# A change to a kernel

A Trainium2 kernel in raw Bass. Each change is traced through the code before it is run; then its result is given, and at the end why.

## The inputs

From the reference program:

~~~python
kernel_name = 'mk_metaformer_d2_conv_nhwc256_r4_b4b6c2'
~~~

The reference program's inputs, by name, type and shape:

~~~text
x: float32 [4, 16, 16, 64]
L0_conv_in_w: float32 [64, 64]
L0_conv_in_b: float32 [64]
L0_conv_out_w: float32 [64, 64]
L0_conv_out_b: float32 [64]
L0_conv_off_w: float32 [64, 144]
L0_conv_off_b: float32 [144]
L0_conv_mask_w: float32 [64, 72]
L0_conv_mask_b: float32 [72]
L0_conv_dw_k: float32 [64, 1, 3, 3]
L0_conv_bn_g: float32 [64]
L0_conv_bn_b: float32 [64]
L0_conv_bn_m: float32 [64]
L0_conv_bn_v: float32 [64]
L0_ffn_gate_w: float32 [64, 8]
L0_ffn_gate_b: float32 [8]
L0_ffn_W1: float32 [8, 64, 128]
L0_ffn_b1: float32 [8, 128]
L0_ffn_W2: float32 [8, 128, 64]
L0_ffn_b2: float32 [8, 64]
L1_conv_w_init: float32 [1, 1, 64, 64]
L1_conv_b_init: float32 [64]
L1_conv_w_off: float32 [4, 3, 3, 16, 18]
L1_conv_b_off: float32 [4, 18]
L1_conv_w_dw: float32 [4, 3, 3, 1, 144]
L1_conv_b_dw: float32 [4, 144]
L1_conv_w_pw: float32 [4, 1, 1, 144, 16]
L1_conv_b_pw: float32 [4, 16]
L1_ffn_gate_w: float32 [64, 8]
L1_ffn_gate_b: float32 [8]
L1_ffn_w1: float32 [8, 64, 256]
L1_ffn_b1: float32 [8, 256]
L1_ffn_w2: float32 [8, 256, 64]
L1_ffn_b2: float32 [8, 64]
~~~

## The kernel

This version passes the check below. Parts that the changes do not touch are left out, as marked.

~~~python
from contextlib import ExitStack
import concourse.bass as bass
# ... lines 3 to 8 stand in the diff
AX = mybir.AxisListType
B, H, W, C = 4, 16, 16, 64
P = 128
J = B * H * W // P
HC = J
K = 9
G0, C0 = 8, 8
G1, C1 = 4, 16
GP0, GP1 = G0 * K, G1 * K
E, F0, F1 = 8, 128, 256
T = B * H * W
CAP = -(-5 * B * H * W // (4 * E))
SLOTS = E * CAP
ST_N = SLOTS // P
QE = CAP // ST_N
# ... lines 24 to 26 left out
D0, D1 = 2 * WIN0 + 1, 3
N0, N1 = 2 * R0 + 1, 2 * R1 + 1
# ... lines 29 to 34 stand in the diff
        t, off = t[0], t[1] + off
    pitch = 1
    for s in t.shape[1:]:
        pitch *= s
    return bass.AP(tensor=t, offset=p0 * pitch + off,
                   ap=[[dims[0][0] * pitch, dims[0][1]]] + [list(d) for d in dims[1:]])
def program(nc, a, out):
    ctx = ExitStack()
    with ctx:
        def sb(name, *shape, dt=F32):
            return ctx.enter_context(nc.sbuf_tensor(name, list(shape), dt))
        sems = {}
        def sem(name):
            if name not in sems:
                sems[name] = ctx.enter_context(nc.semaphore(name))
            return sems[name]
# ... lines 51 to 54 left out
        slots_in = nc.dram_tensor("slots_in", [SLOTS + T, C], F32)
        slots_out = nc.dram_tensor("slots_out", [SLOTS, C], F32)
# ... lines 57 to 62 stand in the diff
        x3 = x1
        xn = sb("xn", P, J, 2, C)
        xT = sb("xT", C + 1, J, P)
# ... lines 66 to 70 left out
        ident = sb("ident", P, P)
        tri = sb("tri", P, P)
        img = sb("img", P, J, C)
# ... lines 74 to 81 left out
        flagf = sb("flagf", P, 4)
        flagi = sb("flagi", 1, 4, dt=I32)
        w_in = sb("w_in", C + 1, C)
        w_out = sb("w_out", C + 1, C)
        w_om = sb("w_om", P, 3 * GP0)
        b_om = sb("b_om", P, 3 * GP0)
        w_dc = sb("w_dc", P, K + 4)
        bn = sb("bn", P, 8)
# ... lines 90 to 96 stand in the diff
        b_of = sb("b_of", 72, 1)
        w_dp = sb("w_dp", P, 5, K + C1 + 1)
# ... lines 99 to 101 left out
        b_pw = sb("b_pw", C, 1)
        b_cv = sb("b_cv", C, 1)
# ... lines 104 to 110 stand in the diff
        t2 = sb("t2", P, J, E)
        oh1 = sb("oh1", P, J, E)
        oh2 = sb("oh2", P, J, E)
        ex = sb("ex", P, J, E)
        cw = sb("cw", P, J, E)
        m1 = sb("m1", P, J)
# ... lines 117 to 123 stand in the diff
        posf = sb("posf", P, J)
        lost = sb("lost", P, J)
        wtok = sb("wtok", P, J)
# ... lines 127 to 143 left out
        ring = sb("ring", P, 5120)
# ... lines 145 to 154 left out
        def bigv(off, *dims, p=P):
            return V(big, 0, off, [[1, p], *dims])
# ... lines 157 to 159 left out
        AW = 0
        NA = J * G0 * N0 * N0
        AW = TY + D0 * J * GP0
# ... lines 163 to 168 left out
        XS, XST = 0, ST_N * C
        HS = XST + SLOTS
# ... lines 171 to 176 stand in the diff
            py, px = divmod(2 * kt, 3)
            dy, dx = divmod(d, 3)
# ... lines 179 to 185 left out
        def _(sp):
            def load(dst, name, s="wts"):
                sp.dma_start(dst, a[name]).then_inc(sem(s), 16)
            sp.dma_start(x0[:, :, :], a["x"].rearrange("b (r q) w c -> (b r q w) c", r=H)
                         .rearrange("(p j) c -> p j c", j=J)).then_inc(sem("x_in"), 16)
            for hf in range(2):
                sp.dma_start(w_dc[C * hf:C * hf + C, :], a["dc"]).then_inc(sem("w_conv0"), 16)
            load(w_in[:, :], "w_in", "w_proj0")
            for hf in range(2):
                sp.dma_start(w_om[C * hf:C * hf + C, :], a["om"]).then_inc(sem("w_offm"), 16)
            sp.dma_start(b_om[:, :], V2(a["omb"], [[0, P], [1, 3 * GP0]])).then_inc(sem("w_offm"), 16)
            sp.wait_ge(sem("zero_set"), 1)
            for pad, reach in ((pad0, R0), (pad1, R1)):
                n = B * (H + 2 * reach) * (W + 2 * reach) * C // P
                sp.dma_start(V2(pad, [[n, P], [1, n]]), zero[:, 0:n]).then_inc(sem("pad_zeroed"), 16)
# ... lines 201 to 212 left out
            sp.dma_start(w_dp[:, 0:4, :], a["w_dp_a"].rearrange("(t q) n -> q t n", t=4)).then_inc(sem("w_dp"), 16)
# ... lines 214 to 217 left out
            sp.dma_start(w_21[:, :, :], a["w_21"].rearrange("(t q) n -> q t n", q=P)).then_inc(sem("w_ffn1"), 16)
            load(b_21[:, :], "b_21", "w_ffn1")
            def image_out(pad, reach, ready, stored):
                wd = W + 2 * reach
                sp.wait_ge(sem(ready), 1)
# ... lines 223 to 230 stand in the diff
                size = (HC + 2 * reach) * C
                sp.wait_ge(sem(stored), 16 * B)
                for b in range(B):
                    for h in range(2):
                        src = V2(pad, [[wd * C, H], [wd * C, n], [1, size]],
                                 off=(b * (H + 2 * reach) * wd + HC * h) * C)
                        dst = V(big, 32 * b + h, 0, [[2, H], [size, n], [1, size]])
                        sp.dma_start(dst, src).then_inc(sem(arrived), 16)
            def general_loads(tag):
                wd = W + 2 * RB
                flag = sp.value_load(flagi[0:1, tag:tag + 1], min_val=0, max_val=1)
                with sp.If(flag > 0):
# ... lines 243 to 245 left out
                    sp.wait_ge(sem(f"wide_zero{tag}"), 16)
                    for b in range(B):
                        dst = V2(wide, [[wd * C, H], [HC * C, 2], [1, HC * C]],
                                 off=((b * (H + 2 * RB) + RB) * wd + RB) * C)
                        sp.dma_start(dst, img[32 * b:32 * b + 32, :, :]).then_inc(sem(f"wide_img{tag}"), 16)
                    sp.wait_ge(sem(f"wide_img{tag}"), 16 * B)
                    with sp.Fori(1, NB + 1) as i:
                        sp.wait_ge(sem(f"fslab_used{tag}"), i)
                        for b in range(B):
                            rows = wide.ap()[b, bass.ds(i - 1, H), :, :].rearrange("r w c -> r (w c)")
# ... lines 256 to 261 left out
            sp.wait_ge(sem("pad_zeroed"), 32)
            image_out(pad0, R0, "img0", "pad0_stored")
            slabs_in(pad0, R0, "pad0_stored", "slab0")
            sp.wait_ge(sem("flag0"), 1)
            general_loads(0)
            sp.wait_ge(sem("img1"), 1)
            image_out(pad1, R1, "img1", "pad1_stored")
            slabs_in(pad1, R1, "pad1_stored", "slab1")
            sp.wait_ge(sem("flag1"), 1)
            general_loads(1)
            sp.wait_ge(sem("scattered"), 16 * J)
            sp.dma_start(bigv(XS, [1, ST_N * C]), V2(slots_in, [[ST_N * C, P], [1, ST_N * C]])
                         ).then_inc(sem("slots_loaded"), 16)
            sp.wait_ge(sem("ys"), 1)
# ... lines 276 to 278 left out
            sp.dma_start(out.rearrange("b r w c -> (b r w) c").rearrange("(p j) c -> p j c", j=J),
                         x0[:, :, :]).then_inc(sem("stored"), 16)
            sp.wait_ge(sem("stored"), 16)
        @block.gpsimd
        def _(pool):
            gp = nc.gpsimd
            n = [0]
            def step(ins):
                n[0] += 1
                ins.then_inc(sem("pool_step"), 1)
                pool.wait_ge(sem("pool_step"), n[0])
            gp.memset(mhalf[:, :], -0.5).then_inc(sem("mhalf"), 1)
            gp.memset(V(cpad, 0, 0, [[1, P], [1, 2 * NP0]]), 0.0).then_inc(sem("cpad_zero"), 1)
            step(gp.memset(ident[:, :], 0.0))
            gp.affine_select(out=ident[:, :], in_=ident[:, :], compare_op=ALU.not_equal, fill=1.0, base=0,
                             pattern=[[-1, P]], channel_multiplier=1).then_inc(sem("ident"), 1)
            gp.memset(zero[:, :], 0.0).then_inc(sem("zero_set"), 1)
            def inv_std(k, eps):
                pool.wait_ge(sem("mhalf"), 1)
                pool.wait_ge(sem("var"), k)
                gp.tensor_tensor(rstd[:, :], veps[:, :], mhalf[:, :], ALU.pow).then_inc(sem("rstd"), 1)
            inv_std(1, 0)
            pool.wait_ge(sem("bnv"), 1)
            gp.tensor_tensor(bn[:, 1:2], bn[:, 0:1], mhalf[:, 0:1], ALU.pow).then_inc(sem("bnr"), 1)
# ... lines 303 to 305 left out
            gp.memset(bigv(AW, [1, NA]), 0.0).then_inc(sem("A_zero"), 1)
# ... lines 307 to 319 left out
            for i, w in enumerate(order):
                if i >= 2:
                    pool.wait_ge(sem("acc0"), PE_COUNT(order[i - 2]))
                wy, wx = divmod(w, N0)
                gp.tensor_tensor(V(ring, 0, 2304 + 512 * (i % 2), [[1, P], [C0, J * G0], [1, C0]]),
# ... lines 325 to 330 stand in the diff
            gp.iota(e4[:, :], [[1, G1]], base=0, channel_multiplier=0,
                    allow_small_or_imprecise_dtypes=True).then_inc(sem("pidx"), 1)
            gp.iota(trash[:, :], [[1, J]], base=SLOTS, channel_multiplier=J,
# ... lines 334 to 345 left out
            gp.tensor_tensor(two[:, :], ident[:, 0:C], ident[:, C:P], ALU.add).then_inc(sem("two"), 1)
            gp.memset(big1e4[:, 0, :], 1.0e4)
            gp.memset(big1e4[:, 1, :], -1.0e4)
            gp.memset(big1e4[:, 2, :], 0.0).then_inc(sem("limits"), 1)
# ... lines 350 to 358 left out
            for kt in range(5):
                rows = P if kt < 4 else C
                gp.tensor_tensor(V(w_pb, 0, kt * C, [[1, rows], [C1, G1], [1, C1]]),
                                 V(w_dp, 0, kt * 26 + K, [[1, rows], [0, G1], [1, C1]]),
                                 V(gsel, 0, 0, [[1, rows], [1, G1], [0, C1]]), ALU.mult).then_inc(sem("w_pb"), 1)
            pool.wait_ge(sem("w_pb"), 5)
            for kt in range(5):
                rows = P if kt < 4 else C
# ... lines 367 to 370 left out
            gp.memset(bigv(ST, [1, 5 * STN]), 0.0).then_inc(sem("st_zero"), 1)
            pool.wait_ge(sem("slab1"), 128)
            pool.wait_ge(sem("pairs"), 9)
            for kt in range(5):
                for d in POOL_D:
                    k = kt * len(POOL_D) + POOL_D.index(d)
                    if k >= 3:
                        pool.wait_ge(sem("pool_pr1_used"), k - 2)
                    sample_product(gp, k % 3, kt, d).then_inc(sem("pool_pr1"), 1)
# ... lines 380 to 393 left out
        def _(act):
            sc = nc.scalar
            def copy_T(k, src_bank, m=C):
# ... lines 397 to 399 left out
                sc.copy(xT[0:m, :, :], bank(src_bank, 0, m, [1, J * P])).then_inc(sem("xT"), 1)
            def gate_exp(k):
                act.wait_ge(sem("gate_in"), k)
                sc.activation(ex[:, :, :], lgw[:, :, :], ACT.Exp).then_inc(sem("gate_ex"), 1)
            copy_T(1, 0)
            act.wait_ge(sem("img0_ps"), 1)
            sc.copy(img[:, :, :], bank(2, 0, P, [1, 512])).then_inc(sem("img0"), 1)
# ... lines 407 to 413 left out
            for k in range(D0):
                if k:
                    act.wait_ge(sem("tentx"), k)
                sc.activation(abx[:, :], ox[:, :], ACT.Abs, bias=cval[:, k:k + 1]).then_inc(sem("abx"), 1)
# ... lines 418 to 420 left out
                if k == 0:
                    act.wait_ge(sem("mask_in"), 1)
                    sc.activation(ml[:, :], ml[:, :], ACT.Exp).then_inc(sem("mask_e"), 1)
# ... lines 424 to 440 stand in the diff
            act.wait_ge(sem("w_of"), 48)
            act.wait_ge(sem("offT_ps"), 1)
            sc.activation(offT, bank(0, 0, 72, [1, 1024]), ACT.Identity, bias=b_of[:, 0:1]
                          ).then_inc(sem("offT"), 1)
            act.wait_ge(sem("st_zero"), 1)
            for kt in range(5):
                rows = P if kt < 4 else C
# ... lines 448 to 455 left out
            sc.activation(convT[0:C, :], bank(4, 0, C, [1, 1024]), ACT.Identity, bias=b_cv[:, 0:1]
# ... lines 457 to 464 stand in the diff
                if n % 2 == 0:
                    act.wait_ge(sem("h1_ps"), n + 1)
                    w = min(3, 2 * E - 3 * n) * CAP
                    sc.activation(bigv(HS + n * 3 * CAP, [1, w]), bank(n, 0, P, [1, w]), ACT.Relu
                                  ).then_inc(sem("h1_act"), 1)
        @block.tensor
        def _(pe):
            mm, tr = nc.tensor.matmul, nc.tensor.transpose
            def xn_transposes(k, first_bank=0):
                pe.wait_ge(sem("xn"), k)
                pe.wait_ge(sem("ident"), 1)
# ... lines 476 to 484 left out
            pe.wait_ge(sem("ident"), 1)
# ... lines 486 to 488 left out
            pe.wait_ge(sem("xT"), 1)
# ... lines 490 to 501 left out
            for w in PE_ORDER:
# ... lines 503 to 506 left out
                src = (V(ring, 0, 2304 + 512 * (i % 2), [[1, P], [1, 512]]) if who == "pool" else
# ... lines 508 to 511 left out
            pe.wait_ge(sem("off_max"), 1)
            tr(bank(2, 0, 1, [1, P]), flagf[:, 0:1], ident[:, :]).then_inc(sem("off_maxT"), 1)
            pe.wait_ge(sem("o_tok"), 1)
            for j in range(J):
                last = tr(bank(j // 4, 0, C, [1, P], off=(j % 4) * P), o_tok[:, j, :], ident[:, :])
            last.then_inc(sem("xT_ps"), 1)
# ... lines 518 to 558 stand in the diff
            project(w_i1[:, 0, :], 2, C, "img1_ps")
            for n in range(2):
                last = mm(bank(4 + n, 0, P, [1, 512]), w_i1[:, :, :], xT[:, 4 * n:4 * n + 4, :], start=True, stop=True)
# ... lines 562 to 579 left out
            pe.wait_ge(sem("off_max"), 2)
            tr(bank(6, 0, 1, [1, P]), flagf[:, 1:2], ident[:, :]).then_inc(sem("off_maxT"), 1)
            pe.wait_ge(sem("w_pb"), 5)
            for kt in range(5):
                rows = P if kt < 4 else C
# ... lines 585 to 588 left out
            for kt in range(5):
                rows = TAPS(kt) * C
# ... lines 591 to 616 left out
            pe.wait_ge(sem("xT"), 5)
            pe.wait_ge(sem("w_ffn1"), 64)
            project(w_g1[:, :], 4, E, "gate_ps", slot=E)
# ... lines 620 to 633 stand in the diff
            last.then_inc(sem("xs_ps"), 1)
# ... lines 635 to 642 left out
            for e in range(E):
# ... lines 644 to 647 left out
                for f in range(2):
                    last = mm(bank((6, 0, 1)[e // 3], 0, C, [1, CAP], off=(e % 3) * CAP), w_21[:, 2 * e + f, :],
                              bigv(HS + (2 * e + f) * CAP, [1, CAP]), start=(f == 0), stop=(f == 1),
                              skip_group_check=True)
# ... lines 652 to 659 left out
        def _(dve):
            v = nc.vector
            n = [0]
            def step(ins):
# ... lines 664 to 686 stand in the diff
                v.tensor_scalar(flagi[0:1, tag:tag + 1], flagf[0:1, 2:3], limit, None, op).then_inc(sem(f"flag{tag}"), 1)
                dve.wait_ge(sem(f"flag{tag}"), 1)
            v.memset(xT[C:C + 1, :, :], 1.0).then_inc(sem("ones_row"), 1)
# ... lines 690 to 695 left out
            dve.wait_ge(sem("xT"), 1)
            for hf in range(2):
                for b in range(2):
                    last = v.tensor_copy(V(cpad, C * hf, b * NP0 + W + 2 + 1, [[1, C], [1, J], [W + 2, H], [HC, 2]]),
                                         bank(0, C * hf, C * hf + C, [P, J], [2, H], [1, 2],
                                              off=32 * (2 * hf + b)))
            step(last)
            n_dw = 15 * (W + 2) + W
            for tap in range(K):
                ky, kx = divmod(tap, 3)
                src = V(cpad, 0, ky * (W + 2) + kx, [[1, P], [NP0, 2], [1, n_dw]])
                dst = V(dwc, 0, 0, [[1, P], [H * (W + 2), 2], [1, n_dw]])
# ... lines 708 to 711 left out
                else:
                    v.scalar_tensor_tensor(dst, src, w_dc[:, tap:tap + 1], dst, ALU.mult, ALU.add).then_inc(sem("dwc"), 1)
# ... lines 714 to 716 left out
            v.tensor_tensor(bn[:, 3:4], w_dc[:, K + 1:K + 2], bn[:, 4:5], ALU.subtract).then_inc(sem("bn"), 1)
# ... lines 718 to 726 left out
            v.tensor_tensor(V(ml, 0, 0, [[1, P], [K, J * G0], [1, K]]), V(ml, 0, 0, [[1, P], [K, J * G0], [1, K]]),
                            V(m64, 0, 0, [[1, P], [1, J * G0], [0, K]]), ALU.subtract).then_inc(sem("mask_in"), 1)
# ... lines 729 to 732 left out
            v.tensor_reduce(flagf[:, 0:1], fy[:, 0:GP0 * J], AX.X, ALU.max).then_inc(sem("off_max"), 1)
# ... lines 734 to 745 left out
            for c in range(D0 * D0):
                dy, dx = divmod(c, D0)
                if c % 2:
                    dve.wait_ge(sem("poolw"), c // 2 + 1)
                    src = V(ring, 0, 576 * ((c // 2) % 2), [[1, P], [K, J * G0], [3, 3], [1, 3]])
                else:
# ... lines 752 to 754 left out
                    src = V(ring, 0, 1152, [[1, P], [K, J * G0], [3, 3], [1, 3]])
                dst = bigv(AW + dx * N0 + dy, [N0 * N0, J * G0], [N0, 3], [1, 3])
# ... lines 757 to 794 left out
            def tent_loop(tag, width, xs, ys, prepare, consume):
# ... lines 796 to 807 left out
                dve.sem_inc(sem(f"fslab_used{tag}"), 1)
                with dve.Fori(1, NB + 1) as i:
# ... lines 810 to 824 left out
                    dve.sem_inc(sem(f"fslab_used{tag}"), 1)
# ... lines 826 to 845 left out
            v.tensor_tensor(o_tok[:, :, :].rearrange("p j (g c) -> p (j g) c", c=C0),
                            V(ring, 0, 3328, [[1, P], [C0, J * G0], [1, C0]]),
# ... lines 848 to 854 stand in the diff
                return V(t, 0, 0, [[1, P], [1, J], [0, E]])
            def first_of_max(src, m, dst):
                step(v.tensor_reduce(m[:, :], je(src), AX.X, ALU.max))
                step(v.tensor_tensor(je(t1), je(src), bc(m), ALU.is_equal))
# ... lines 859 to 873 stand in the diff
            layernorm(2, x1, 1e-5, 1)
            dve.wait_ge(sem("gate_ps"), 1)
            step(v.tensor_copy(je(lg), bank(4, 0, P, [E, J], [1, E])))
            first_of_max(lg, m1, oh1)
            v.tensor_tensor(je(lgw), je(lg), bc(m1), ALU.subtract).then_inc(sem("gate_in"), 1)
            step(v.tensor_scalar(je(t2), je(oh1), -BIGV, None, ALU.mult))
            step(v.tensor_tensor(je(t2), je(lg), je(t2), ALU.add))
            first_of_max(t2, m2, oh2)
            step(v.tensor_tensor(je(oh1), je(oh1), je(oh2), ALU.add))
            dve.wait_ge(sem("gate_ex"), 1)
# ... lines 884 to 891 stand in the diff
            step(v.tensor_scalar(pidx[:, 3:4], pidx[:, 0:1], 4, 3, ALU.logical_shift_right, ALU.bitwise_and))
            step(v.tensor_copy(pf[:, :], pidx[:, :]))
            step(v.tensor_scalar(pf[:, 1:2], pf[:, 1:2], float(HC), None, ALU.mult))
            v.tensor_scalar(gsel[:, :], e4[:, :], pf[:, 3:4], None, ALU.is_equal).then_inc(sem("gsel"), 1)
# ... lines 896 to 906 stand in the diff
                for b in range(B):
                    last = v.tensor_copy(
                        V(cpad1, C * hf, b * NP0 + (W + 2) * (1 - hf) + 1, [[1, C], [1, J], [W + 2, H], [HC, 2]]),
# ... lines 910 to 916 stand in the diff
            step(v.tensor_scalar(val1[:, :], loc1[:, :], W - 1.0, None, ALU.is_lt))
            step(v.tensor_scalar(loc1[:, :], loc1[:, :], 0.0, W - 1.0, ALU.max, ALU.min))
            v.tensor_tensor(u1[:, :], loc1[:, :], base1[:, :], ALU.subtract).then_inc(sem("off1"), 1)
            dve.wait_ge(sem("off1"), 1)
            step(v.tensor_reduce(flagf[:, 1:2], u1[:, :], AX.X, ALU.max, apply_absolute_value=True))
            v.tensor_copy(flagf[:, 3:4], flagf[:, 1:2]).then_inc(sem("off_max"), 1)
# ... lines 923 to 929 left out
            for d in range(9):
                dy, dx = divmod(d, 3)
                v.tensor_tensor(bigv(AD + d * J * GP1, [GP1, J], [1, GP1]),
                                bigv(T1 + dy * NT + GP1, [2 * GP1, J], [1, GP1]),
                                bigv(T1 + dx * NT, [2 * GP1, J], [1, GP1]), ALU.mult).then_inc(sem("pairs"), 1)
            dve.wait_ge(sem("pairs"), 9)
            flag_finish(1, 6, 1.0, ALU.is_gt)
# ... lines 937 to 943 stand in the diff
                            for g in range(G1):
                                o = c0 + g * K + (t if c0 == 0 else 3 * t)
                                vw = V(u1, 0, o, [[1, P], [2 * GP1, J], [3 if c0 == 0 else 1, 3]])
                                v.tensor_scalar(vw, vw, float(t - 1), None, ALU.add).then_inc(sem("general_prep1"), 1)
                    dve.wait_ge(sem("general_prep1"), 24)
                    for c0, dst in ((0, ox), (GP1, oy)):
                        v.tensor_copy(V(dst, 0, 0, [[1, P], [GP1, J], [1, GP1]]),
                                      V(u1, 0, c0, [[1, P], [2 * GP1, J], [1, GP1]])).then_inc(sem("general_prep1"), 1)
# ... lines 952 to 957 left out
                def consume1(istep, slab):
                    istep(v.tensor_tensor(fx[:, 0:J * GP1], fx[:, 0:J * GP1], ml[:, 0:J * GP1], ALU.mult))
                    for p in range(K):
                        istep(v.tensor_tensor(V(ring, 0, 3072, [[1, P], [C1, J * G1], [1, C1]]),
                                              slab.rearrange("p (g c) -> p g c", c=C1),
                                              V(fx, 0, p, [[1, P], [K, J * G1], [0, C1]]), ALU.mult))
# ... lines 964 to 970 stand in the diff
                m = [0]
# ... lines 972 to 977 left out
                for kt in range(5):
# ... lines 979 to 983 left out
                    for i, (who, d) in enumerate(REST):
# ... lines 985 to 987 left out
                        else:
                            k = kt * len(POOL_D) + POOL_D.index(d)
                            dve.wait_ge(sem("pool_pr1"), k + 1)
                            add = v.tensor_tensor(smp, smp, rv(k % 3, kt), ALU.add)
                        if who == "pool":
                            add.then_inc(sem("pool_pr1_used"), 1)
                            dve.wait_ge(sem("pool_pr1_used"), k + 1)
                        else:
                            sstep(add)
                    dve.sem_inc(sem("sampled"), 1)
# ... lines 998 to 1000 left out
            for b in range(B):
                v.tensor_copy(V(convT_of, C, b * H * W, [[1, C], [1, (H - 1) * W]]),
                                     bank(4, C, P, [1, (H - 1) * W], off=b * H * W + W)).then_inc(sem("convT_up"), 1)
            v.memset(V(convT_of, C, (H - 1) * W, [[1, C], [H * W, B], [1, W]]), 0.0).then_inc(sem("convT_up"), 1)
# ... lines 1005 to 1010 left out
            v.tensor_tensor(je(lgw), je(lg), bc(m1), ALU.subtract).then_inc(sem("gate_in"), 1)
# ... lines 1012 to 1014 left out
            v.tensor_tensor(cum[:, J - 1, :], cum[:, J - 2, :], oh1[:, J - 1, :], ALU.add).then_inc(sem("tot"), 1)
            dve.wait_ge(sem("before"), 1)
# ... lines 1017 to 1027 left out
            step(v.tensor_scalar(lost[:, :], lost[:, :], -1.0, 1.0, ALU.mult, ALU.add))
            dve.wait_ge(sem("gate_ex"), 2)
# ... lines 1030 to 1036 stand in the diff
                          ).then_inc(sem("xsT2"), 1)
            for nb in range(HB):
                if nb % 2:
                    dve.wait_ge(sem("h1_ps"), nb + 1)
# ... lines 1041 to 1059 stand in the diff
                if op is None:
                    step(v.tensor_tensor(nmask[:, :], ys, ys, ALU.not_equal))
                else:
                    step(v.tensor_scalar(nmask[:, :], ys, limit, None, op))
                step(v.copy_predicated(ys, nmask[:, :], V(big1e4, 0, col, [[1, P], [0, J * C]])))
            v.tensor_tensor(x0[:, :, :], x3[:, :, :], ysum[:, :, :], ALU.add).then_inc(sem("x4"), 1)
def V2(t, dims, off=0):
    if isinstance(t, bass.AP):
        return bass.AP(tensor=t.tensor, offset=t.offset + off, ap=[list(d) for d in dims])
    return bass.AP(tensor=t, offset=off, ap=[list(d) for d in dims])
def OWNER(w):
    return ("pool", "sum", "dve", "pool", "sum", "pool", "sum")[w % 7]
# ... lines 1072 to 1088 stand in the diff
    import concourse.bacc as _bacc
    from concourse.bass_utils import run_bass_kernel_spmd as _run
    i = {k: np.asarray(v) for k, v in inputs.items()}
    def rows(*parts):
        return np.concatenate(parts, axis=0)
    om = i["L0_conv_off_w"].reshape(C, GP0, 2).transpose(0, 2, 1).reshape(C, 2 * GP0)
    omb = i["L0_conv_off_b"].reshape(GP0, 2).transpose(1, 0).reshape(2 * GP0)
# ... lines 1096 to 1101 left out
    data = {
# ... lines 1103 to 1105 left out
        "w_in": rows(i["L0_conv_in_w"], i["L0_conv_in_b"][None]),
        "om": np.concatenate([om, i["L0_conv_mask_w"]], axis=1),
        "omb": np.concatenate([omb, i["L0_conv_mask_b"]]),
        "w_out": rows(i["L0_conv_out_w"], i["L0_conv_out_b"][None]),
# ... lines 1110 to 1116 stand in the diff
        "w_dp_a": w_dp[:4 * P], "w_dp_b": w_dp[4 * P:],
        "b_pw": i["L1_conv_b_pw"].reshape(C, 1),
# ... lines 1119 to 1129 stand in the diff
    out = nc.dram_tensor("out_0_dram", (B, H, W, C), F32, kind="ExternalOutput").ap()
    program(nc, aps, out)
    r = _run(nc, [arrays], core_ids=[0])
    return r.results[0]["out_0_dram"]
~~~

## The check

Each version is built for the chip and then run in the instruction-level simulator with its race detector on. The run must end, and the outputs must be finite and agree with the reference within bounds. A version can fail by a data race, a semaphore race, a deadlock, NaN or inf, wrong values, a read of memory that it has not written, or a refusal by the build. The simulator fills memory that was never written with NaN and refuses most reads of bytes that still belong to an earlier tile.

## Change 1, to the kernel above

~~~diff
--- before.py
+++ after.py
@@ -3,6 +3,7 @@
 from concourse import mybir
 F32 = mybir.dt.float32
 I32 = mybir.dt.int32
+BF16 = mybir.dt.bfloat16
 U32 = mybir.dt.uint32
 ALU = mybir.AluOpType
 ACT = mybir.ActivationFunctionType
@@ -29,6 +30,7 @@
 HB = -(-2 * E // 3)
 RB = 15
 NB = 2 * RB + 1
+NPART = 3
 BIGV = 3.4028234663852886e38
 def V(t, p0, off, dims):
     if isinstance(t, tuple):
@@ -57,6 +59,8 @@
         ps = ctx.enter_context(nc.psum_tensor("ps", [P, 8, 512], F32))
         def bank(i, p0, p1, *dims, off=0):
             return V(ps, p0, 512 * i + off, [[1, p1 - p0], *dims])
+        def cwT_bank(j0=0, nj=J):
+            return ps[0:NPART * E, 7, :].bitcast(BF16)[:, j0 * P:(j0 + nj) * P]
         x0 = sb("x0", P, J, C)
         x1 = sb("x1", P, J, C)
         x2 = sb("x2", P, J, C)
@@ -90,7 +94,9 @@
         w_g0 = sb("w_g0", C + 1, E)
         w_10 = sb("w_10", C + 1, E * F0)
         w_20 = sb("w_20", F0, E * C)
-        b_20 = sb("b_20", E, C)
+        b_20 = sb("b_20", NPART * E, C)
+        b_rest = sb("b_rest", NPART * E, C)
+        b_parts = sb("b_parts", NPART * E, NPART, C, dt=BF16)
         w_i1 = sb("w_i1", C + 1, 2, C)
         w_of = sb("w_of", P, 2, 54)
         w_ob = sb("w_ob", P, 2, 3, 72)
@@ -104,7 +110,7 @@
         w_g1 = sb("w_g1", C + 1, E)
         w_11 = sb("w_11", C + 1, E * F1)
         w_21 = sb("w_21", P, 2 * E, C)
-        b_21 = sb("b_21", E, C)
+        b_21 = sb("b_21", C, E)
         lg = sb("lg", P, J, E)
         lgw = sb("lgw", P, J, E)
         t1 = sb("t1", P, J, E)
@@ -117,7 +123,12 @@
         m2 = sb("m2", P, J)
         den = sb("den", P, J)
         cum = sb("cum", P, J, E)
-        cwT = sb("cwT", E, J, P)
+        cw_parts = sb("cw_parts", P, J, NPART, E, dt=BF16)
+        cw_rest = sb("cw_rest", P, J, E)
+        cwT = sb("cwT", NPART * E, J, P, dt=BF16)
+        ident_bf = sb("ident_bf", P, P, dt=BF16)
+        pick = sb("pick", NPART * E, E, P, dt=BF16)
+        pick8 = sb("pick8", NPART * E, E)
         ysum = sb("ysum", P, J, C)
         trash = sb("trash", P, J)
         slot = sb("slot", P, J)
@@ -171,6 +182,7 @@
         YT = HS + 2 * E * CAP
         YS = YT + SLOTS
         YG = YS + ST_N * C
+        Y0 = E * 512
         assert ST + 5 * STN <= BIG, ST + 5 * STN
         block = ctx.enter_context(nc.Block())
         def sample_product(eng, slot, kt, d):
@@ -223,8 +235,7 @@
                 for b in range(B):
                     dst = V2(pad, [[wd * C, H], [HC * C, 2], [1, HC * C]],
                              off=((b * (H + 2 * reach) + reach) * wd + reach) * C)
-                    sp.dma_start(dst, V(img, 32 * b, 0, [[2, H], [1, 2], [1, HC * C]])
-                                 if False else img[32 * b:32 * b + 32, :, :]).then_inc(sem(stored), 16)
+                    sp.dma_start(dst, img[32 * b:32 * b + 32, :, :]).then_inc(sem(stored), 16)
             def slabs_in(pad, reach, stored, arrived):
                 wd = W + 2 * reach
                 n = 2 * reach + 1
@@ -325,6 +336,17 @@
                                  bigv(wy * SLAB0 + wx * C, [C0, J * G0], [1, C0]),
                                  bigv(AW + wx * N0 + wy, [N0 * N0, J * G0], [0, C0]),
                                  ALU.mult).then_inc(sem("pool_pr0"), 1)
+            gp.tensor_copy(ident_bf[:, :], ident[:, :]).then_inc(sem("ident_bf"), 1)
+            n_pe = NPART * E
+            step(gp.tensor_tensor(pick8[:, :], ident[0:n_pe, 0:E], ident[0:n_pe, E:2 * E], ALU.add))
+            step(gp.tensor_tensor(pick8[:, :], pick8[:, :], ident[0:n_pe, 2 * E:3 * E], ALU.add))
+            gp.tensor_copy(pick[:, :, :], V(pick8, 0, 0, [[1, n_pe], [1, E], [0, P]])).then_inc(sem("pick"), 1)
+            pool.wait_ge(sem("w_ffn0"), 64)
+            step(gp.tensor_copy(b_parts[:, 0, :], b_20[:, :]))
+            step(gp.tensor_tensor(b_rest[:, :], b_20[:, :], b_parts[:, 0, :], ALU.subtract))
+            step(gp.tensor_copy(b_parts[:, 1, :], b_rest[:, :]))
+            step(gp.tensor_tensor(b_rest[:, :], b_rest[:, :], b_parts[:, 1, :], ALU.subtract))
+            gp.tensor_copy(b_parts[:, 2, :], b_rest[:, :]).then_inc(sem("b_parts"), 1)
             inv_std(2, 0)
             gp.memset(V(cpad1, 0, 0, [[1, P], [1, B * NP0]]), 0.0).then_inc(sem("cpad1_zero"), 1)
             gp.iota(pidx[:, 0:1], [[0, 1]], base=0, channel_multiplier=1).then_inc(sem("pidx"), 1)
@@ -424,17 +446,20 @@
             copy_T(2, 0)
             copy_T(3, 0)
             gate_exp(1)
-            for hf in range(2):
-                for e in range(E):
-                    i = hf * E + e
-                    act.wait_ge(sem("h0_ps"), i + 1)
-                    if hf == 1 and e == 0:
-                        act.wait_ge(sem("y0_ps"), 4)
-                    sc.activation(bigv(e * 512, [1, 512]), bank(i % 2, 0, F0, [1, 512]), ACT.Gelu
-                                  ).then_inc(sem("h0"), 1)
-                if hf == 0:
+            for u in range(2 * E):
+                act.wait_ge(sem("h0_ps"), u + 1)
+                if u >= E:
+                    act.wait_ge(sem("y0_ps"), u - E + 1)
+                sc.activation(bigv((u % E) * 512, [1, 512]), bank(u % 2, 0, F0, [1, 512]), ACT.Gelu
+                              ).then_inc(sem("h0"), 1)
+                if u == AHEAD - 1:
                     act.wait_ge(sem("cwT_ps"), 1)
-                    sc.copy(cwT[:, :, :], bank(6, 0, E, [1, J * P])).then_inc(sem("cwT"), 1)
+                    sc.copy(cwT[:, :, :], cwT_bank()).then_inc(sem("cwT"), 1)
+                if u == E + AHEAD_Y:
+                    act.wait_ge(sem("y0_ps"), E)
+                    sc.copy(bigv(Y0, [1, 512], p=C), bank(4, 0, C, [1, 512])).then_inc(sem("yT0"), 1)
+            act.wait_ge(sem("y0_ps"), 2 * E)
+            sc.copy(bigv(Y0 + 512, [1, 512], p=C), bank(5, 0, C, [1, 512])).then_inc(sem("yT0"), 1)
             copy_T(4, 0)
             act.wait_ge(sem("img1_ps"), 1)
             sc.copy(img[:, :, :], bank(2, 0, P, [1, 512])).then_inc(sem("img1"), 1)
@@ -457,8 +482,6 @@
                           ).then_inc(sem("convT"), 1)
             copy_T(5, 0)
             gate_exp(2)
-            act.wait_ge(sem("cwT_ps"), 2)
-            sc.copy(cwT[:, :, :], bank(6, 0, E, [1, J * P])).then_inc(sem("cwT"), 1)
             act.wait_ge(sem("xs_ps"), 1)
             sc.copy(bigv(XST, [1, 1024], p=C), bank(0, 0, C, [1, 1024])).then_inc(sem("xsT"), 1)
             for n in range(HB):
@@ -518,41 +541,59 @@
             pe.wait_ge(sem("xT"), 2)
             pe.wait_ge(sem("w_o0"), 16)
             project(w_out[:, :], 2, C, "x1_ps")
-            def experts(tag, n, w1, w2, b2, k):
-                for hf in range(2):
-                    for f in range(n):
-                        i = hf * n + f
-                        if i >= 2:
-                            pe.wait_ge(sem(f"h{tag}"), i - 1)
-                        mm(bank(i % 2, 0, P, [1, 512]), w1[:, P * f:P * f + P],
-                           xT[:, 4 * hf:4 * hf + 4, :], start=True, stop=True).then_inc(sem(f"h{tag}_ps"), 1)
-                    if hf == 0:
-                        pe.wait_ge(sem("cw"), k)
-                        for j in range(J):
-                            last = tr(bank(6 + j // 4, 0, E, [1, P], off=(j % 4) * P), cw[:, j, :], ident[:, :])
-                        last.then_inc(sem("cwT_ps"), 1)
-                        pe.wait_ge(sem("cwT"), k)
-                        for j in range(J):
-                            last = mm(bank(5, 0, P, [1, C], off=C * j), cwT[:, j, :], b2[:, :], start=True, stop=True)
-                        last.then_inc(sem("yb_ps"), 1)
-                    pe.wait_ge(sem(f"h{tag}"), (hf + 1) * n)
-                    for jj in range(4):
-                        i = 4 * hf + jj
-                        if i >= 2:
-                            pe.wait_ge(sem(f"y{tag}_used"), i - 1)
-                        per = n // E
-                        for e in range(E):
-                            for f in range(per):
-                                ft = e * per + f
-                                last = mm(bank(2 + i % 2, 0, P, [1, C], off=e * C),
-                                          bigv(ft * 512 + jj * P, [1, P]), w2(ft), start=(f == 0), stop=(f == per - 1),
-                                          skip_group_check=True)
-                        last.then_inc(sem(f"y{tag}_ps"), 1)
             xn_transposes(2)
             pe.wait_ge(sem("xT"), 3)
             pe.wait_ge(sem("w_ffn0"), 64)
             project(w_g0[:, :], 4, E, "gate_ps", slot=E)
-            experts(0, E, w_10, lambda f: w_20[:, C * f:C * f + C], b_20, 1)
+            def hidden(u):
+                hf, e = divmod(u, E)
+                if u >= 2:
+                    pe.wait_ge(sem("h0"), u - 1)
+                mm(bank(u % 2, 0, F0, [1, 512]), w_10[:, F0 * e:F0 * e + F0], xT[:, 4 * hf:4 * hf + 4, :],
+                   start=True, stop=True).then_inc(sem("h0_ps"), 1)
+            def gates(u):
+                hf, e = divmod(u, E)
+                if u >= 2:
+                    pe.wait_ge(sem("hw"), u - 1)
+                mm(bank(2 + u % 2, 0, F0, [1, 512]), pick[:, e, :], cwT[:, 4 * hf:4 * hf + 4, :],
+                   start=True, stop=True).then_inc(sem("cwb_ps"), 1)
+            def biases(hf):
+                for part in range(NPART):
+                    mm(bank(4 + hf, 0, C, [1, 512]), b_parts[:, part, :], cwT[:, 4 * hf:4 * hf + 4, :],
+                       start=(part == 0), stop=False, skip_group_check=True)
+            def outputs_by_token(hf):
+                pe.wait_ge(sem("yT0"), hf + 1)
+                for j in range(4 * hf, 4 * hf + 4):
+                    last = tr(bank(6, 0, P, [1, C], off=j * C), bigv(Y0 + j * P, [1, P], p=C), ident[0:C, 0:C])
+                last.then_inc(sem("y0_tok"), 1)
+            for u in range(AHEAD):
+                hidden(u)
+            pe.wait_ge(sem("cw"), 1)
+            pe.wait_ge(sem("ident_bf"), 1)
+            for j in range(J):
+                last = tr(cwT_bank(j, 1), cw_parts[:, j, :, :], ident_bf[:, :])
+            last.then_inc(sem("cwT_ps"), 1)
+            for u in range(AHEAD, E):
+                hidden(u)
+            pe.wait_ge(sem("cwT"), 1)
+            pe.wait_ge(sem("pick"), 1)
+            pe.wait_ge(sem("b_parts"), 1)
+            gates(0)
+            gates(1)
+            biases(0)
+            biases(1)
+            for u in range(2 * E):
+                hf, e = divmod(u, E)
+                pe.wait_ge(sem("hw"), u + 1)
+                mm(bank(4 + hf, 0, C, [1, 512]), w_20[:, C * e:C * e + C], bigv((u % E) * 512, [1, 512]),
+                   start=False, stop=(e == E - 1), skip_group_check=True).then_inc(sem("y0_ps"), 1)
+                if u + 2 < 2 * E:
+                    gates(u + 2)
+                if u + E < 2 * E:
+                    hidden(u + E)
+                if u == E + 2:
+                    outputs_by_token(0)
+            outputs_by_token(1)
             xn_transposes(3)
             pe.wait_ge(sem("xT"), 4)
             pe.wait_ge(sem("w_i1"), 32)
@@ -620,14 +661,6 @@
             pe.wait_ge(sem("tri"), 1)
             pe.wait_ge(sem("tot"), 1)
             mm(bank(5, 0, P, [1, E]), tri[:, :], cum[:, J - 1, :], start=True, stop=True).then_inc(sem("before"), 1)
-            pe.wait_ge(sem("cw"), 2)
-            for j in range(J):
-                last = tr(bank(6 + j // 4, 0, E, [1, P], off=(j % 4) * P), cw[:, j, :], ident[:, :])
-            last.then_inc(sem("cwT_ps"), 1)
-            pe.wait_ge(sem("cwT"), 2)
-            for j in range(J):
-                last = mm(bank(7, 0, P, [1, C], off=C * j), cwT[:, j, :], b_21[:, :], start=True, stop=True)
-            last.then_inc(sem("yb_ps"), 1)
             pe.wait_ge(sem("slots_loaded"), 16)
             for i in range(ST_N):
                 last = tr(bank(i // 4, 0, C, [1, P], off=(i % 4) * P), bigv(XS + i * C, [1, C]), ident[:, :])
@@ -664,23 +697,21 @@
                 n[0] += 1
                 ins.then_inc(sem("dve_step"), 1)
                 dve.wait_ge(sem("dve_step"), n[0])
-            def layernorm(k, src, eps, dup):
-                for j in range(J):
+            def moments(src, columns):
+                for j in columns:
                     last = v.bn_stats(stats[:, j, :], src[:, j, :])
                 step(last)
-                for j in range(J):
+                for j in columns:
                     last = v.bn_aggr(aggr[:, j, :], stats[:, j, :])
                 step(last)
+            def layernorm(k, src, eps, dup, columns=range(J)):
+                moments(src, columns)
                 v.tensor_scalar(veps[:, :], aggr[:, :, 1], eps, None, ALU.add).then_inc(sem("var"), 1)
                 dve.wait_ge(sem("rstd"), k)
                 for j in range(J):
                     last = v.tensor_scalar(xn[:, j, 0:dup, :], V(src, 0, j * C, [[1, P], [0, dup], [1, C]]),
                                            aggr[:, j, 0:1], rstd[:, j:j + 1], ALU.subtract, ALU.mult)
                 last.then_inc(sem("xn"), 1)
-            def off_flag(tag, src, width, limit, op):
-                step(v.tensor_reduce(flagf[:, tag:tag + 1], src, AX.X, ALU.max, apply_absolute_value=True))
-                v.tensor_copy(flagf[:, 2:3], flagf[:, tag:tag + 1]).then_inc(sem("off_max"), 1)
-                return limit, op
             def flag_finish(tag, src_bank, limit, op):
                 dve.wait_ge(sem("off_maxT"), tag + 1)
                 step(v.tensor_reduce(flagf[0:1, 2:3], bank(src_bank, 0, 1, [1, P]), AX.X, ALU.max))
@@ -848,7 +879,6 @@
                             V(r64, 0, 0, [[1, P], [1, J * G0], [0, C0]]), ALU.mult).then_inc(sem("o_tok"), 1)
             dve.wait_ge(sem("x1_ps"), 1)
             step(v.tensor_tensor(x1[:, :, :], x0[:, :, :], bank(2, 0, P, [1, 512]), ALU.add))
-            JE3 = [[8, J], [1, 8]]
             def je(t):
                 return t[:, :, :]
             def bc(t):
@@ -859,15 +889,6 @@
                 step(v.tensor_tensor(je(t1), je(t1), je(jneg), ALU.mult))
                 step(v.tensor_reduce(den[:, :], je(t1), AX.X, ALU.max))
                 step(v.tensor_tensor(je(dst), je(t1), bc(den), ALU.is_equal))
-            def weighted_sum(tag):
-                for i in range(J):
-                    dve.wait_ge(sem(f"y{tag}_ps"), i + 1)
-                    v.tensor_tensor(V(ring, 0, (i % 2) * E * C, [[1, P], [C, E], [1, C]]), bank(2 + i % 2, 0, P, [C, E], [1, C]),
-                                    V(cw, 0, i * E, [[1, P], [1, E], [0, C]]), ALU.mult
-                                    ).then_inc(sem(f"y{tag}_used"), 1)
-                    dve.wait_ge(sem(f"y{tag}_used"), i + 1)
-                    step(v.tensor_reduce(ysum[:, i, :], V(ring, 0, (i % 2) * E * C, [[1, P], [1, C], [C, E]]),
-                                         AX.X, ALU.add))
             for e in range(E):
                 last = v.memset(jneg[:, :, e:e + 1], float(E - e))
             step(last)
@@ -884,8 +905,12 @@
             step(v.tensor_reduce(den[:, :], je(ex), AX.X, ALU.add))
             step(v.reciprocal(m2[:, :], den[:, :]))
             step(v.tensor_tensor(je(t1), je(oh1), je(ex), ALU.mult))
-            v.tensor_tensor(je(cw), je(t1), bc(m2), ALU.mult).then_inc(sem("cw"), 1)
-            dve.wait_ge(sem("cw"), 1)
+            step(v.tensor_tensor(je(cw), je(t1), bc(m2), ALU.mult))
+            step(v.tensor_copy(cw_parts[:, :, 0, :], je(cw)))
+            step(v.tensor_tensor(je(cw_rest), je(cw), cw_parts[:, :, 0, :], ALU.subtract))
+            step(v.tensor_copy(cw_parts[:, :, 1, :], je(cw_rest)))
+            step(v.tensor_tensor(je(cw_rest), je(cw_rest), cw_parts[:, :, 1, :], ALU.subtract))
+            v.tensor_copy(cw_parts[:, :, 2, :], je(cw_rest)).then_inc(sem("cw"), 1)
             dve.wait_ge(sem("pidx"), 3)
             step(v.tensor_scalar(pidx[:, 1:2], pidx[:, 0:1], 1, 1, ALU.bitwise_and, ALU.bitwise_and))
             step(v.tensor_scalar(pidx[:, 2:3], pidx[:, 0:1], 1, 15, ALU.logical_shift_right, ALU.bitwise_and))
@@ -896,11 +921,20 @@
             for c0, col in ((0, 1), (GP1, 2)):
                 vw = V(base1, 0, c0, [[1, P], [2 * GP1, J], [1, GP1]])
                 step(v.tensor_scalar(vw, vw, pf[:, col:col + 1], None, ALU.add))
-            weighted_sum(0)
-            dve.wait_ge(sem("yb_ps"), 1)
-            step(v.tensor_tensor(ysum[:, :, :], ysum[:, :, :], bank(5, 0, P, [C, J], [1, C]), ALU.add))
-            step(v.tensor_tensor(x2[:, :, :], x1[:, :, :], ysum[:, :, :], ALU.add))
-            layernorm(3, x2, 1e-6, 1)
+            def add_outputs(hf):
+                dve.wait_ge(sem("y0_tok"), hf + 1)
+                step(v.tensor_tensor(x2[:, 4 * hf:4 * hf + 4, :], x1[:, 4 * hf:4 * hf + 4, :],
+                                     bank(6, 0, P, [1, 4 * C], off=4 * hf * C), ALU.add))
+            for u in range(2 * E):
+                dve.wait_ge(sem("h0"), u + 1)
+                dve.wait_ge(sem("cwb_ps"), u + 1)
+                hid = bigv((u % E) * 512, [1, 512])
+                v.tensor_tensor(hid, hid, bank(2 + u % 2, 0, F0, [1, 512]), ALU.mult).then_inc(sem("hw"), 1)
+                if u == E + 4:
+                    add_outputs(0)
+                    moments(x2, range(4))
+            add_outputs(1)
+            layernorm(3, x2, 1e-6, 1, range(4, J))
             dve.wait_ge(sem("imgT_ps"), 1)
             dve.wait_ge(sem("cpad1_zero"), 1)
             for hf in range(2):
@@ -910,7 +944,6 @@
                         bank(4, C * hf, C * hf + C, [P, J], [2, H], [1, 2], off=32 * b))
             last.then_inc(sem("cpad1"), 1)
             dve.wait_ge(sem("off1_ps"), 1)
-            FU = [[1, P], [1, J * 2 * GP1]]
             step(v.tensor_tensor(V(loc1, 0, 0, [[1, P], [2 * GP1, J], [1, 2 * GP1]]),
                                  bank(2, 0, P, [P, J], [1, 2 * GP1]),
                                  V(base1, 0, 0, [[1, P], [2 * GP1, J], [1, 2 * GP1]]), ALU.add))
@@ -937,7 +970,9 @@
             flag = dve.value_load(flagi[0:1, 1:2], min_val=0, max_val=1)
             with dve.If(flag > 0):
                 U = V(u1, 0, 0, [[1, P], [2 * GP1, J], [1, GP1]])
-                dve.sem_inc(sem("pool_pr1_used"), 5 * len(POOL_D))
+                for k in range(5 * len(POOL_D)):
+                    dve.wait_ge(sem("pool_pr1"), k + 1)
+                    dve.sem_inc(sem("pool_pr1_used"), 1)
                 def prepare1():
                     for c0 in (0, GP1):
                         for t in range(3):
@@ -964,7 +999,6 @@
                         smp = bigv(SM + p * C, [K * C, J], [1, C])
                         istep(v.tensor_tensor(smp, smp, V(ring, 0, 3072, [[1, P], [C, J], [1, C]]), ALU.add))
                 tent_loop(1, J * GP1, ox[:, 0:J * GP1], oy[:, 0:J * GP1], prepare1, consume1)
-                dve.wait_ge(sem("pool_pr1"), 5 * len(POOL_D))
                 dve.sem_inc(sem("sampled"), 5)
             with dve.Else():
                 dve.wait_ge(sem("slab1"), 128)
@@ -1030,7 +1064,6 @@
             step(v.tensor_reduce(den[:, :], je(ex), AX.X, ALU.add))
             step(v.reciprocal(m2[:, :], den[:, :]))
             step(v.tensor_tensor(wtok[:, :], lost[:, :], m2[:, :], ALU.mult))
-            v.tensor_tensor(je(cw), je(oh1), bc(wtok), ALU.mult).then_inc(sem("cw"), 1)
             v.memset(V(big, C, XST, [[1, 1], [1, SLOTS]]), 1.0).then_inc(sem("xsT"), 1)
             dve.wait_ge(sem("xs_ps"), 1)
             v.tensor_copy(bigv(XST + 1024, [1, SLOTS - 1024], p=C), bank(2, 0, C, [1, SLOTS - 1024])
@@ -1041,19 +1074,19 @@
                     w = min(3, 2 * E - 3 * nb) * CAP
                     v.tensor_scalar(bigv(HS + nb * 3 * CAP, [1, w]), bank(nb, 0, P, [1, w]), 0.0, None, ALU.max
                                     ).then_inc(sem("h1_dve"), 1)
+            dve.wait_ge(sem("w_ffn1"), 64)
             for g, (b, e0, ne) in enumerate(((6, 0, 3), (0, 3, 3), (1, 6, 2))):
                 dve.wait_ge(sem("yT_ps"), g + 1)
                 for e in range(ne):
-                    last = v.tensor_copy(bigv(YT + (e0 + e) * QE, [P, ST_N], [1, QE], p=C),
-                                         bank(b, 0, C, [QE, ST_N], [1, QE], off=e * CAP))
+                    last = v.tensor_scalar(bigv(YT + (e0 + e) * QE, [P, ST_N], [1, QE], p=C),
+                                           bank(b, 0, C, [QE, ST_N], [1, QE], off=e * CAP),
+                                           b_21[:, e0 + e:e0 + e + 1], None, ALU.add)
                 last.then_inc(sem("yT"), 1)
             dve.wait_ge(sem("ys_ps"), 1)
             v.tensor_copy(bigv(YS, [1, ST_N * C]), bank(3, 0, P, [1, ST_N * C])).then_inc(sem("ys"), 1)
             dve.wait_ge(sem("gathered"), 16 * J)
             step(v.tensor_tensor(ysum[:, :, :], bigv(YG, [C, J], [1, C]), V(wtok, 0, 0, [[1, P], [1, J], [0, C]]),
                                  ALU.mult))
-            dve.wait_ge(sem("yb_ps"), 2)
-            step(v.tensor_tensor(ysum[:, :, :], ysum[:, :, :], bank(7, 0, P, [C, J], [1, C]), ALU.add))
             dve.wait_ge(sem("limits"), 1)
             ys = V(ysum, 0, 0, [[1, P], [1, J * C]])
             for op, limit, col in ((ALU.is_gt, BIGV, 0), (ALU.is_lt, -BIGV, 1), (None, None, 2)):
@@ -1072,17 +1105,14 @@
 PE_ORDER = [w for w in range(N0 * N0) if OWNER(w) != "sum"]
 def PE_COUNT(w):
     return PE_ORDER.index(w) + 1
+AHEAD = 6
+AHEAD_Y = 1
 def TAPS(kt):
     return 2 if kt < 4 else 1
 POOL_D = (1, 2, 4, 5, 7, 8)
 DVE_D = (0, 3, 6)
 REST = (("pool", 1), ("pool", 2), ("dve", 6), ("pool", 4), ("pool", 5), ("pool", 7), ("pool", 8))
-_ORDER = [w for w in range(N0 * N0) if OWNER(w) != "sum"]
-def PE_COUNT(w):
-    return PE_ORDER.index(w) + 1
-def POOL1(c):
-    return c % 9 in (2, 5, 8)
-_ORDER = ["x", "dc", "w_in", "om", "omb", "w_out", "w_g0", "w_10", "w_20", "b_20", "w_i1", "w_of_a", "w_of_b",
+INPUTS = ["x", "dc", "w_in", "om", "omb", "w_out", "w_g0", "w_10", "w_20", "b_20", "w_i1", "w_of_a", "w_of_b",
           "b_of", "w_dp_a", "w_dp_b", "b_pw", "w_g1", "w_11", "w_21", "b_21"]
 def kernel(**inputs):
     import numpy as np
@@ -1110,7 +1140,7 @@
         "w_g0": rows(i["L0_ffn_gate_w"], i["L0_ffn_gate_b"][None]),
         "w_10": rows(i["L0_ffn_W1"].transpose(1, 0, 2).reshape(C, E * F0), i["L0_ffn_b1"].reshape(1, E * F0)),
         "w_20": i["L0_ffn_W2"].transpose(1, 0, 2).reshape(F0, E * C),
-        "b_20": i["L0_ffn_b2"],
+        "b_20": rows(*[i["L0_ffn_b2"]] * NPART),
         "w_i1": rows(i["L1_conv_w_init"].reshape(C, C), i["L1_conv_b_init"][None]),
         "w_of_a": w_of[:P], "w_of_b": w_of[P:],
         "b_of": b_of,
@@ -1119,11 +1149,11 @@
         "w_g1": rows(i["L1_ffn_gate_w"], i["L1_ffn_gate_b"][None]),
         "w_11": rows(i["L1_ffn_w1"].transpose(1, 0, 2).reshape(C, E * F1), i["L1_ffn_b1"].reshape(1, E * F1)),
         "w_21": i["L1_ffn_w2"].reshape(E * F1, C),
-        "b_21": i["L1_ffn_b2"],
+        "b_21": i["L1_ffn_b2"].T,
     }
     nc = _bacc.Bacc("TRN2", target_bir_lowering=False, num_devices=1)
     arrays, aps = {}, {}
-    for name in _ORDER:
+    for name in INPUTS:
         v = np.ascontiguousarray(data[name])
         arrays[f"in_{name}_dram"] = v
         aps[name] = nc.dram_tensor(f"in_{name}_dram", v.shape, F32, kind="ExternalInput").ap()
~~~

### Trace

1. Hunks in diff order.
- `BF16` and `NPART = 3` are added. `cwT_bank` views PSUM bank 7, partitions 0..23, as bf16.
- `b_20` grows to 24 rows. `b_rest`, `b_parts`, `cw_parts`, `cw_rest`, `ident_bf`, `pick` and `pick8` are new, and `cwT` becomes bf16. `b_21` becomes [C, E].
- `Y0 = E * 512` is new in `big`. A dead `if False` goes from `image_out`.
- Pool builds `ident_bf`, `pick` and `b_parts` before `inv_std(2, 0)`.
- ACT gets one loop of 16 Gelu units, with the `cwT` copy at u = AHEAD-1 and a `yT0` copy at u = E+AHEAD_Y. Its layer-1 `cwT` copy goes.
- PE: `experts` becomes `hidden`, `gates`, `biases` and `outputs_by_token`. Its layer-1 `cw` transposes and `yb_ps` go.
- DVE: `moments` is split out, `weighted_sum` goes, the `cw` split and an `hw` loop arrive, `pool_pr1_used` is stepped one at a time, and `b_21` is added in the `yT` copy.
- Host: `AHEAD = 6`, `AHEAD_Y = 1`, `INPUTS`, tripled `b_20`, transposed `b_21`.

2. `cwT_bank`: 512 fp32 words are 1024 bf16, and J*P = 1024, so the view fills one 2 KiB bank exactly. The transposes take bf16 input [128, 24] with a bf16 identity and write 24 x 128 runs of even length starting at multiples of 256 bytes. The Trainium skill's PSUM page says each element then lands at its own address. Legal.

3. Could Pool read `ident` before its own write completes? `affine_select` increments `ident`, and the new copy follows the `order` loop, in which `pool.wait_ge(sem("acc0"), PE_COUNT(order[i - 2]))` waits on PE work. PE has already executed `pe.wait_ge(sem("ident"), 1)`. That chain orders it.

4. `pick8` row r sums ident[r, e] + ident[r, 8+e] + ident[r, 16+e], which is 1 where r mod 8 = e. The rows of `cwT` are part*8+e, so `pick[:, e, :]` sums the three parts of gate e over 128 outputs. Each Pool write is stepped before its reader, and the last ones signal `pick` and `b_parts`. `b_parts` row part'*8+e holds one piece of bias e. Contracting over 24 rows and three pieces gives the sum of all products. The values are right.

5. Banks at the start of layer 0's experts. Bank 4 held `gate_ps`; DVE copied it under a step before `cw`, and `biases(0)` follows `pe.wait_ge(sem("cw"), 1)`. Bank 2 held `x1_ps`, which DVE read under a step before `xn` 2. Banks 0 and 1 were read by `copy_T(3, 0)`, and PE waits for `xT` 3. These uses are ordered.

6. PE prologue. `hidden(0)` to `hidden(5)`: the last waits for `h0` >= 4. ACT issues units 0..5 and after u = 5 (AHEAD-1) waits for `cwT_ps` 1. PE gives that after `cw` 1, which DVE produces without needing `h0`. `hidden(6)` needs `h0` 5 and `hidden(7)` needs `h0` 6, both reached before ACT's wait. `cwT` then comes from ACT, and `gates(0)`, `gates(1)` and the biases run. The prologue proceeds.

7. ACT in the main loop. u = 6 and 7 give `h0` 7 and 8. u = 8 waits for `h0_ps` 9 and `y0_ps` 1, and gives `h0` 9. u = 9 waits for `h0_ps` 10 and `y0_ps` 2, and gives `h0` 10. Then `if u == E + AHEAD_Y:` is true, since 8 + 1 = 9, and `act.wait_ge(sem("y0_ps"), E)` asks for 8.

8. Can PE reach `y0_ps` 8 while `h0` stands at 10? Each trip does one output matmul (+1 on `y0_ps`), then `gates(u + 2)`, then `hidden(u + E)`.
- Trip 0: `y0_ps` 1, `hidden(8)` waits for `h0` 7. Passes.
- Trip 1: `y0_ps` 2, `hidden(9)` waits for `h0` 8. Passes.
- Trip 2: `y0_ps` 3, `hidden(10)` waits for `h0` 9. Passes after ACT u = 8.
- Trip 3: `y0_ps` 4, `hidden(11)` waits for `h0` 10. Passes after ACT u = 9.
- Trip 4: `y0_ps` 5, `gates(6)` waits for `hw` 5, then `hidden(12)` waits for `h0` 11.
`h0` 11 is the increment of ACT u = 10, which stands after the wait for `y0_ps` 8. PE's output matmuls 5, 6 and 7 stand after `hidden(12)`.

9. Could another increment break this? `y0_ps` is raised only by the PE output matmul and `h0` only by the ACT activation, in the printed code. DVE's `hw` loop can run to `hw` 6 or beyond, but it raises neither. PE sits at `h0` >= 11 with `h0` = 10, and ACT sits at `y0_ps` >= 8 with `y0_ps` = 5. Both queues execute waits in program order, so the cycle holds on every schedule.

10. Remaining places. Bank 6: PE's `outputs_by_token(1)` needs `yT0` 2, hence `y0_ps` 16, hence `hw` 16, which DVE issues after the stepped `add_outputs(0)` at u = 12. That would be ordered. Layer-0 `big` use: units fill columns 0..4095 and `Y0` takes 4096..5119, so they are disjoint.

11. The flag branch of DVE now waits for `pool_pr1` k+1 before each increment of `pool_pr1_used`. Pool needs k-2 for k >= 3, so this advances. `b_21[:, e:e+1]` is a [64, 1] scalar beside 64-partition operands, and `w_ffn1` 64 is awaited first. Removing layer-1 `cw`, `cwT` and `yb_ps` drops producers and waiters together.

12. Nothing printed fails earlier than the loop: operands are legal and the prologue is ordered. The forecast is a certain hang in layer 0's experts, with ACT after unit 9 waiting on PE trip 7 and PE trip 4 waiting on ACT unit 10.

Verdict before the run: it deadlocks (chance of passing: 2 in 100).

### Result

The version deadlocked.

~~~text
DeadlockException: Deadlock detected!
simulate(): machine quiescent with 45 timeline(s) still parked — deadlock:
  core 0 I-168: parked on SemWait { wait: SyncWait { sync_type: semaphore, id: 121, ant_name: Some("img1"), wait_mode: sem_ge_imm, wait_value: Some(1), wait_reg: None }, receive_overhead_ns: 0 }
  core 0 I-1735: parked on SemWait { wait: SyncWait { sync_type: semaphore, id: 210, ant_name: Some("cwb_ps"), wait_mode: sem_ge_imm, wait_value: Some(8), wait_reg: None }, receive_overhead_ns: 7 }
  core 0 I-410: parked on SemWait { wait: SyncWait { sync_type: semaphore, id: 139, ant_name: Some("var"), wait_mode: sem_ge_imm, wait_value: Some(3), wait_reg: None }, receive_overhead_ns: 35 }
  core 0 I-606: parked on SemWait { wait: SyncWait { sync_type: semaphore, id: 188, ant_name: Some("y0_ps"), wait_mode: sem_ge_imm, wait_value: Some(8), wait_reg: None }, receive_overhead_ns: 8 }
  core 0 I-876: parked on SemWait { wait: SyncWait { sync_type: semaphore, id: 185, ant_name: Some("h0"), wait_mode: sem_ge_imm, wait_value: Some(11), wait_reg: None }, receive_overhead_ns: 29 }
[cut]
~~~

## Trying a fix

Steps 7 and 8 found this: I-606 is ACT's wait for `y0_ps` 8, I-876 PE's for `h0` 11. Before output 8, trip 6's `hidden(14)` needs `h0` 13, given by unit 12. So the copy must follow unit 12 or a later one: `AHEAD_Y` at least 4.

~~~diff
--- before.py
+++ after.py
@@ -1107,5 +1107,5 @@
     return PE_ORDER.index(w) + 1
 AHEAD = 6
-AHEAD_Y = 1
+AHEAD_Y = 4
 def TAPS(kt):
     return 2 if kt < 4 else 1
~~~

After unit 12, `h0` is 13, so trip 6 passes and trip 7 raises `y0_ps` to 8 before `hidden(15)` asks for `h0` 14. ACT copies bank 4, and `yT0` arrives for trip 10's `outputs_by_token(0)`, which frees DVE's wait at u = 12. The risk is a later fault that the hang hid, in left-out lines or in the new layer-1 bias path; the printed waits order both. Chance of passing: 88 in 100.

The patched version passed the check.

The pass confirms that the loop ends with the copy after unit 12, and that the later code then runs; the patched version was not run on a chip. It cures the fault and keeps the copy inside the loop, giving up only its place before units 10 to 12. One forecast clause is too strong: "the printed waits order both" cannot speak for left-out lines, which only the run covers.

## Why change 1 failed

The deciding rule comes from the code: each engine's stream meets its waits in order, so a wait may ask only for increments that can be made without anything that stands after it in its own stream. Before the change, ACT waited for `y0_ps` 4 at `hf == 1`, and PE's first-half outputs needed no `h0` beyond 8. A chip would hang too, since the Trainium skill's page on debugging hangs names unsatisfiable semaphore waits as a cause; not run.

The trace in hindsight. The verdict was right. Steps 7 and 8 decided it, and their counts hold.

Step 4 is false in "`b_parts` row part'*8+e holds one piece of bias e". Every such row holds all three pieces, one for each index of the middle dimension, since `b_20` is tripled and `b_parts[:, 0, :]` to `b_parts[:, 2, :]` split each row. Its conclusion on the sum stands.

Step 3 rested on left-out lines for who raises `acc0`, and step 5 for the bodies of `project` and `xn_transposes`, so for every bank that they write. The patched version differs from the failing one only in `AHEAD_Y`, so the simulator found no fault in what it executed of the code of steps 2 to 6, 10 and 11. Whether the run took the flag branch of step 11 is not shown.

To carry over. When a wait is placed in a stream that feeds another engine, compare the count it asks for with the count the other engine can reach using, of this stream's increments, only those issued before that wait. Include the waits of the run-ahead work that the other engine does between its own increments.
